# A change to a kernel

A Trainium2 kernel in raw Bass. Each change is traced through the code before it is run; then its result is given, and at the end why.

## The inputs

From the reference program:

~~~python
kernel_name = 'mk_seq_postln_d1_jaxref_r8_7f47a7'
~~~

The reference program's inputs, by name, type and shape:

~~~text
L0_attn_x_BSE: float32 [4, 1024, 128]
L0_attn_w_q: float32 [128, 16, 64]
L0_attn_w_k: float32 [128, 16, 64]
L0_attn_w_v: float32 [128, 16, 64]
L0_attn_w_o: float32 [128, 16, 64]
L0_ffn_W_exp: float32 [128, 512]
L0_ffn_b_exp: float32 [512]
L0_ffn_up_weights: float32 [9, 256, 2, 2]
L0_ffn_up_bias: float32 [512]
L0_ffn_down_weights: float32 [9, 256, 2, 2]
L0_ffn_W_con: float32 [512, 128]
L0_ffn_b_con: float32 [128]
L0_ffn_down_bias: float32 [128]
~~~

## The kernel

This version passes the check below. Parts that the changes do not touch are left out, as marked.

~~~python
from contextlib import ExitStack
import concourse.bass as bass
from concourse import mybir
from concourse.alu_op_type import AluOpType as ALU
ACT = mybir.ActivationFunctionType
F32 = mybir.dt.float32
F32R = mybir.dt.float32r
AX_X = mybir.AxisListType.X
P = 128
B, S, D = 4, 1024, 128
H, K = 16, 64
PAIRS = H // 2
UNITS = B * PAIRS
TILES = S // P
CH = 512
CHUNKS = S // CH
TPC = CH // P
HID = 512
HT = HID // P
STAGES = 9
EPS = 1e-5
LOWEST = -3.0e38
STEPS = [(qc, kt) for qc in range(CHUNKS) for kt in range(TPC * (qc + 1))]
NS = len(STEPS)
START = [max(0, kt * P - qc * CH) for qc, kt in STEPS]
DIAG = [kt >= TPC * qc for qc, kt in STEPS]
ND = sum(DIAG)
ADDS = [kt > 0 for _, kt in STEPS]
NA = sum(ADDS)
LAG = 2
PRING = 3
# ... lines 32 to 37 left out
MAXES = [("max", ((h, 0, 0), (h, 1, 0))) for h in range(2)]
# ... lines 39 to 61 left out
NSC = 2
assert 2 * NS % NSC == 0
class At:
# ... lines 65 to 70 left out
    def bank(self):
# ... lines 72 to 75 left out
    def value(self):
        v = 0
        if self.b is not None and self.cb:
            v = self.b * self.cb
        if self.j is not None and self.cj:
# ... lines 81 to 98 stand in the diff
        def sb(name, shape, dt=F32):
            return ctx.enter_context(nc.sbuf_tensor(name, shape, dt))
        def sem(name):
            return ctx.enter_context(nc.semaphore(name))
        X = sb("X", [P, B * TILES, D])
        XTH = sb("XTH", [P, B * S], F32R)
        XTL = sb("XTL", [P, B * S], F32R)
        WQKV = sb("WQKV", [P, 3, H * K])
        WOT = sb("WOT", [P, PAIRS, D])
        OT = sb("OT", [P, PAIRS, S])
        QH = sb("QH", [P, 2, 2, S], F32R)
        QL = sb("QL", [P, 2, 2, S], F32R)
        KHL = sb("KHL", [P, 2, 2, S], F32R)
        KH1 = sb("KH1", [P, 2, 2, S], F32R)
        PR = sb("PR", [P, PRING, 2, CH])
        SUM = sb("SUM", [P, CHUNKS, 2, CH])
        VP = sb("VP", [P, 2, TILES, 2 * K])
        VT = sb("VT", [P, CHUNKS, CH])
        WST = sb("WST", [P, 2, 3, P], F32R)
        CMASK = sb("CMASK", [P, CH])
        IDN = sb("IDN", [P, P])
        ONES = sb("ONES", [P, K])
        R0 = sb("R0", [P, CH])
        R = sb("R", [P, CH])
        MP = sb("MP", [P, 2 * TILES, 2])
        NEGM = sb("NEGM", [P, 2 * TILES])
        NROW = sb("NROW", [2 * TILES, P], F32R)
        MV = sb("MV", [P, B * TILES, 2])
# ... lines 127 to 168 stand in the diff
        qk_hi = sem("qk_hi")
        dup_landed = [sem("dup_landed0"), sem("dup_landed1")]
        ln_made, recip_made, inverse_made = sem("ln_made"), sem("recip_made"), sem("inverse_made")
        negm_made, nrow_made, m_landed = sem("negm_made"), sem("nrow_made"), sem("m_landed")
        scores_ready, exp_done, mask_done = sem("scores_ready"), sem("exp_done"), sem("mask_done")
# ... lines 174 to 184 stand in the diff
            return At(par, PAIRS, 2, b, j)
        def work_base(b, j, par):
            first = j is None and par == 0
            return At(len(PREFETCH) + NF * par - (not first), PER_BATCH, 2 * NF, b, j)
        def fillers(first):
            n, made = 0, []
            for s, fs in enumerate(FILL):
                for f in fs:
                    if first and f == ("norm", 1, 1):
# ... lines 194 to 197 left out
        def next_tokens(b, j, par):
# ... lines 199 to 202 left out
            return ((b * PAIRS + j * 2 + (par + 1)) // PAIRS % B) * S
        def pair_col(j, par, ahead):
            if j is None:
                return (par + ahead) % PAIRS * P
            return ((j * 2 + (par + ahead)) % PAIRS) * P
        def keys_of(part, qt):
            lo = part * CH
            return lo, min(CH, (qt + 1) * P - lo)
        def prob(s, n=None):
            qc, kt = STEPS[s]
            n = CH - START[s] if n is None else n
            return SUM[:, qc, :, 0:n] if kt == 0 else PR[:, s % PRING, :, 0:n]
        block = ctx.enter_context(nc.Block())
        @block.sync
        def _(sp):
# ... lines 218 to 238 stand in the diff
                    cols = slice(c * CH, (c + 1) * CH)
                    sp.wait_ge(qk_hi, (f_unit.times(2 * CHUNKS) + (2 * c + 1)).value())
                    for h, src, dst in ((0, A, Bh), (1, Bh, A)):
                        sp.dma_start(QH[dst, par, h, cols].bitcast(F32), QH[src, par, h, cols].bitcast(F32))\
                            .then_inc(dup_landed[c], 16)
                    sp.wait_ge(qk_hi, (f_unit.times(2 * CHUNKS) + (2 * c + 2)).value())
                    for h, half in ((0, A), (1, Bh)):
                        sp.dma_start(KH1[half, par, h, cols].bitcast(F32), KHL[half, par, h, cols].bitcast(F32))\
                            .then_inc(dup_landed[c], 16)
            def rows(par, f_unit):
                copies(par, f_unit)
                sp.wait_ge(nrow_made, (f_unit + 1).value())
                for h in range(2):
                    row = K if h == 0 else 0
                    dst = QL[row:row + 1, par, h, :].rearrange("a (t c) -> a t c", t=TILES)
                    sp.dma_start(dst.bitcast(F32), NROW[h * TILES:(h + 1) * TILES, :].bitcast(F32)).then_inc(m_landed, 16)
            rows(0, At(0))
            with sp.Fori(0, B) as b:
                for par in range(2):
                    rows(1 - par, unit_at(b, None, par) + 1)
                with sp.Fori(1, PAIRS // 2) as j:
                    for par in range(2):
                        rows(1 - par, unit_at(b, j, par) + 1)
# ... lines 262 to 272 stand in the diff
            nc.gpsimd.memset(CMASK[:], 0.0).then_inc(pool_self, 1)
            pool.wait_ge(pool_self, 1)
            nc.gpsimd.affine_select(out=IDN[:], in_=IDN[:], compare_op=ALU.not_equal, fill=1.0, base=0,
                                    pattern=[[-1, P]], channel_multiplier=1).then_inc(idn_set, 1)
            pool.wait_ge(pool_self, 2)
# ... lines 278 to 297 stand in the diff
                    return
                pool.wait_ge(exp_done, (unit.times(2 * NS) + (2 * s + 2 + EXP_CREDIT)).value())
                pool.sem_inc(pool_passed, 1)
                tri = prob(s, P)
                nc.gpsimd.affine_select(out=tri, in_=tri, compare_op=ALU.is_ge, fill=fill, base=0,
                                        pattern=[[0, 2], [1, P]], channel_multiplier=-1).then_inc(mask_done, 1)
            def add(unit, s):
# ... lines 305 to 309 left out
                else:
                    pool.wait_ge(exp_done, (unit.times(2 * NS) + (2 * s + 2 + EXP_CREDIT)).value())
                pool.wait_ge(pv_done, (unit.times(NS) + (FIRST_OF[qc] + 1 + PV_CREDIT)).value())
                pool.wait_ge(add_done, (unit.times(NA) + (adds_until(s) + ADD_CREDIT)).value())
                total = SUM[:, qc, :, START[s]:]
                nc.gpsimd.tensor_tensor(total, total, prob(s), ALU.add).then_inc(add_done, 1)
            def window(b, j, par, first):
                unit = unit_at(b, j, par)
                for s in range(NS):
                    mask(unit, s)
                    if s > 0:
                        add(unit, s - 1)
                add(unit, NS - 1)
            with pool.Fori(0, B) as b:
                for par in range(2):
                    window(b, None, par, par == 0)
# ... lines 326 to 362 stand in the diff
                return WORK[at.bank()]
            def evacuated(at):
                pe.wait_ge(work_free[at.bank()], (at.uses() + 1).value())
            def filler(f, at, unit, nxt, tokens, numbers):
                w = take_work(at)
                if f[0] == "proj":
                    _, n, c = f
                    if f == ("proj", 0, 0):
                        pe.wait_ge(weights_lo, (unit + 2).value())
                    cols = bass.ds(tokens + c * CH, CH)
                    nc.tensor.matmul(w[:, :], WST[:, 0, n, :], XTH[:, cols], start=True, stop=False)
                    nc.tensor.matmul(w[:, :], WST[:, 1, n, :], XTH[:, cols], start=False, stop=False)
                    t = nc.tensor.matmul(w[:, :], WST[:, 0, n, :], XTL[:, cols], start=False, stop=True)
                elif f[0] == "vt":
                    c = f[1]
                    evacuated(numbers[("proj", 2, c)])
                    for i in range(TPC):
                        t = nc.tensor.transpose(w[:, i * P:(i + 1) * P], VT[:, c, i * P:(i + 1) * P], IDN[:])
                elif f[0] == "max":
# ... lines 382 to 388 left out
                    for h, qt, part in pieces:
                        lo, n = keys_of(part, qt)
# ... lines 391 to 400 left out
            def norm(f, w, unit):
                _, qc, before = f
                pe.wait_ge(add_done, ((unit + -before).times(NA) + (adds_until(LAST_OF[qc] + 1) + ADD_CREDIT)).value())
# ... lines 404 to 406 left out
            def scores(unit, par, s, between):
                qc, kt = STEPS[s]
                q0, n = qc * CH + START[s], CH - START[s]
                for h in range(2):
                    use = 2 * s + h
                    dst = SC[use % NSC][:, 0:n]
                    pe.wait_ge(exp_done, (unit.times(2 * NS) + (use + 1)).value())
# ... lines 414 to 421 left out
            def pv(unit, par, s):
                qc, kt = STEPS[s]
                n = CH - START[s]
                if kt == 0:
                    pe.wait_ge(o_free, (unit.times(CHUNKS) + (qc + 1)).value())
                if DIAG[s]:
                    pe.wait_ge(mask_done, (unit.times(ND) + diags_until(s + 1)).value())
                else:
                    pe.wait_ge(exp_done, (unit.times(2 * NS) + (2 * s + 2 + EXP_CREDIT)).value())
# ... lines 431 to 434 left out
                t.then_inc(pv_done, 1)
            def window(b, j, par, first):
# ... lines 437 to 439 left out
                for s in range(NS):
# ... lines 441 to 449 left out
                    elif not first:
                        pv(unit + -1, 1 - par, NS + s - LAG)
                    fill(len(mine))
            def flush(b):
                unit = At(PAIRS - 1, PAIRS, 0, b)
                for s in range(NS - LAG, NS):
                    pv(unit, 1, s)
                at = At(len(PREFETCH) + PAIRS * NF - 1, PER_BATCH, 0, b)
                norm(("norm", 1, 0), take_work(at), unit)
                pe.wait_ge(o_free, At((PAIRS - 1) * CHUNKS + CHUNKS + O_CREDIT, PAIRS * CHUNKS, 0, b).value())
                tile = 0
                for tiles in OUT_TILES:
                    at = at + 1
                    w = take_work(at)
                    for i in range(tiles):
                        tok = (tile + i) * P
                        for pr in range(PAIRS):
                            t = nc.tensor.matmul(w[:, i * P:(i + 1) * P], OT[:, pr, tok:tok + P], WOT[:, pr, :],
# ... lines 468 to 477 stand in the diff
                with pe.Fori(1, PAIRS // 2) as j:
# ... lines 479 to 496 stand in the diff
                if g >= 2:
                    pe.wait_ge(h2_made, g - 1)
                for i in range(TPC):
                    for t_ in range(HT):
                        t = nc.tensor.matmul(WORK[g % 2][:, i * P:(i + 1) * P], G[g % 2][:, t_, i * P:(i + 1) * P],
# ... lines 502 to 509 stand in the diff
        @block.scalar
        def _(act):
            def hi(dst, src):
                return nc.scalar.activation(dst, src, ACT.Copy)
            def stage_weights(col):
# ... lines 515 to 525 stand in the diff
                if f[0] == "proj":
                    _, n, c = f
                    act.wait_ge(work_ready, (at + 1).value())
                    cols = slice(c * CH, (c + 1) * CH)
                    A, Bh = slice(0, K), slice(K, P)
                    if n == 2:
                        hi(VT[:, c, :], w[:, :]).then_inc(free, 1)
                        return
                    T = QH if n == 0 else KHL
                    hi(T[A, nxt, 0, cols], w[A, :])
                    hi(T[Bh, nxt, 1, cols], w[Bh, :]).then_inc(qk_hi, 1)
                elif f[0] == "vt":
                    c = f[1]
                    act.wait_ge(work_ready, (at + 1).value())
                    if c == 0 and not (at.b is None):
                        act.wait_ge(pv_done, (unit.times(NS) + PV_CREDIT).value())
                    hi(VP[:, nxt, c * TPC:(c + 1) * TPC, :], w[:, :].rearrange("p (t k) -> p t k", t=TPC))\
                        .then_inc(free, 1)
                elif f[0] == "norm":
                    _, qc, back = f
                    norms = (unit + -back).times(CHUNKS) + qc
# ... lines 547 to 550 left out
                    nc.scalar.activation(R0[:, :], R0[:, :], ACT.Exp, scale=-1.0).then_inc(recip_made, 1)
            def exp(unit, s, h):
                qc, kt = STEPS[s]
                n, use = CH - START[s], 2 * s + h
                act.wait_ge(scores_ready, (unit.times(2 * NS) + (use + 1)).value())
                if h == 0 and kt == 0:
                    act.wait_ge(o_free, (unit.times(CHUNKS) + (qc + 1)).value())
# ... lines 558 to 564 stand in the diff
                for s in range(NS):
                    exp(unit, s, 0)
                    mine = [(f, n) for at, f, n in queue if at == s]
                    for i, (f, n) in enumerate(mine):
                        evacuate(f, base + n, unit, 1 - par)
                        if f == ("proj", 2, 1):
                            stage_weights(pair_col(j, par, 2))
                        if i == 0:
                            exp(unit, s, 1)
                    if not mine:
                        exp(unit, s, 1)
            act.wait_ge(rows_set, 1)
            for n, f in enumerate(PREFETCH):
# ... lines 578 to 583 stand in the diff
                with act.Fori(1, PAIRS // 2) as j:
                    for par in range(2):
# ... lines 586 to 603 stand in the diff
            def link(op):
                links[0] += 1
                op.then_inc(dve_self, 1)
# ... lines 607 to 649 stand in the diff
            stage_low(0, At(1))
            for cr, n in ((exp_done, EXP_CREDIT), (pv_done, PV_CREDIT), (o_free, O_CREDIT)):
                dve.sem_inc(cr, n)
            def consume(f, at, unit, nxt, pair=None):
                w = WORK[at.bank()]
                free = work_free[at.bank()]
                if f[0] == "proj" and f[1] < 2:
                    _, n, c = f
                    done = {(0, 0): 1, (1, 0): 2, (0, 1): 3, (1, 1): 4}[(n, c)]
                    dve.wait_ge(qk_hi, ((unit + 1).times(4) + done).value())
                    cols = slice(c * CH, (c + 1) * CH)
                    A, Bh = slice(0, K), slice(K, P)
                    if n == 0:
                        lo(QL[A, nxt, 0, cols], w[A, :], QH[A, nxt, 0, cols])
                        op = lo(QL[Bh, nxt, 1, cols], w[Bh, :], QH[Bh, nxt, 1, cols])
                    else:
                        lo(KHL[Bh, nxt, 0, cols], w[A, :], KHL[A, nxt, 0, cols])
                        op = lo(KHL[A, nxt, 1, cols], w[Bh, :], KHL[Bh, nxt, 1, cols])
                    op.then_inc(free, 1)
                elif f[0] == "max":
                    pieces = f[1]
                    dve.wait_ge(work_ready, (at + 1).value())
                    dve.sem_inc(dve_passed, 1)
# ... lines 673 to 688 left out
                elif f[0] == "mt":
# ... lines 690 to 692 left out
                    nc.vector.tensor_copy(NROW[:, :], w[0:2 * TILES, 0:P]).then_inc(nrow_made, 1)
                    dve.wait_ge(nrow_made, (unit + 2).value())
                    dve.sem_inc(free, 1)
                elif f[0] == "norm":
                    _, qc, back = f
                    norms = (unit + -back).times(CHUNKS) + qc
                    dve.wait_ge(recip_made, (norms + 1).value())
                    nc.vector.tensor_tensor(R[:, :], w[:, :], R0[:, :], ALU.mult).then_inc(free, 1)
                    dve.wait_ge(free, (at.uses() + 1).value())
                    nc.vector.scalar_tensor_tensor(R[:, :], R[:, :], 2.0, R0[:, :], ALU.subtract,
                                                   ALU.mult).then_inc(inverse_made, 1)
                    dve.wait_ge(inverse_made, (norms + 1).value())
                    dst = OT[:, bass.ds(pair, 1), qc * CH:(qc + 1) * CH].rearrange("p a c -> p (a c)")
                    nc.vector.tensor_tensor(dst, O[qc][:, :], R[:, :], ALU.mult).then_inc(o_free, 1)
            def window(b, j, par, first):
                unit, base = unit_at(b, j, par), work_base(b, j, par)
                mine = par if j is None else j * 2 + par
                queue = fillers(first)
                for i in reversed(range(len(queue) - 1)):
                    if queue[i][1][0] == "norm":
                        queue[i], queue[i + 1] = queue[i + 1], queue[i]
# ... lines 714 to 726 stand in the diff
                with dve.Fori(1, PAIRS // 2) as j:
                    for par in range(2):
                        window(b, j, par, False)
                at = At(len(PREFETCH) + PAIRS * NF - 1, PER_BATCH, 0, b)
                unit = At(PAIRS - 1, PAIRS, 0, b)
                consume(("norm", 1, 0), at, unit, 0, pair=PAIRS - 1)
                first = 0
                for tiles in OUT_TILES:
                    at = at + 1
                    dve.wait_ge(work_ready, (at + 1).value())
                    xs = X[:, bass.ds(b * TILES + first, tiles), :]
                    w = WORK[at.bank()][:, 0:tiles * P].rearrange("p (t d) -> p t d", t=tiles)
                    nc.vector.tensor_tensor(xs, w, xs, ALU.add).then_inc(work_free[at.bank()], 1)
                    dve.wait_ge(work_free[at.bank()], (at.uses() + 1).value())
                    dve.sem_inc(dve_passed, 1)
                    for i in range(tiles):
                        nc.vector.bn_stats(BS[:, i, :], X[:, bass.ds(b * TILES + (first + i), 1), :]
                                           .rearrange("p a d -> p (a d)")).then_inc(h1_added, 1)
                    dve.wait_ge(h1_added, b * TILES + (first + tiles))
                    dve.sem_inc(dve_passed, 1)
                    for i in range(tiles):
                        nc.vector.bn_aggr(MVT[:, i, :], BS[:, i, :]).then_inc(aggregated, 1)
                    dve.wait_ge(aggregated, b * TILES + (first + tiles))
# ... lines 750 to 763 stand in the diff
                nc.vector.tensor_tensor(xs, WORK[g % 2][:, :].rearrange("p (t d) -> p t d", t=TPC), xs,
                                        ALU.add).then_inc(h2_made, 1)
                dve.wait_ge(h2_made, g + 1)
                for i in range(TPC):
                    nc.vector.bn_stats(BS[:, i, :], X[:, g * TPC + i, :]).then_inc(h1_added, 1)
# ... lines 769 to 793 stand in the diff
_OUTS = [((B, S, D), "float32")]
def kernel(**inputs):
    import numpy as _np
    import concourse.bacc as _bacc
# ... lines 798 to 801 left out
    for name in _INS:
        a = _np.ascontiguousarray(inputs[name])
        arrays[f"in_{name}_dram"] = a
        args.append(nc.dram_tensor(f"in_{name}_dram", a.shape, _mybir.dt.from_np(a.dtype), kind="ExternalInput").ap())
    for i, (shape, dtype) in enumerate(_OUTS):
        dt = _mybir.dt.from_np(_np.dtype(dtype))
        args.append(nc.dram_tensor(f"out_{i}_dram", shape, dt, kind="ExternalOutput").ap())
# ... lines 809 to 812 left out
~~~

## The check

Each version is built for the chip and then run in the instruction-level simulator with its race detector on. The run must end, and the outputs must be finite and agree with the reference within bounds. A version can fail by a data race, a semaphore race, a deadlock, NaN or inf, wrong values, a read of memory that it has not written, or a refusal by the build. The simulator fills memory that was never written with NaN and refuses most reads of bytes that still belong to an earlier tile.

## Change 1, to the kernel above

~~~diff
--- before.py
+++ after.py
@@ -81,18 +81,16 @@
             v = self.j * self.cj + v
         v = v + self.c
         return v
-def butterfly_stage(eng, y, first, second, w, stage, rows):
+def butterfly_op(eng, y, scratch, w, stage, rows, part):
     s = 2 ** stage
     pairs = y.rearrange("p (n i s) -> p n s i", i=2, s=s)
     w = w.rearrange("p (n s o i) -> p n s o i", s=s, o=2, i=2)
-    shape = "p (n s o) -> p n s o"
-    f, g = first.rearrange(shape, s=s, o=2), second.rearrange(shape, s=s, o=2)
-    n = HID // 2 // s
-    def product(dst, i):
-        src = pairs[:, :, :, i:i + 1].broadcast_to([y.shape[0], n, s, 2])
-        wt = w[:, :, :, :, i] if rows else w[:, :, :, i, :]
-        return eng.tensor_tensor(dst, src, wt, ALU.mult)
-    return [lambda: product(f, 0), lambda: product(g, 1), lambda: eng.tensor_tensor(pairs, f, g, ALU.add)]
+    sides = [scratch[:, i * HID:(i + 1) * HID].rearrange("p (n s o) -> p n s o", s=s, o=2) for i in range(2)]
+    if part == 2:
+        return eng.tensor_tensor(pairs, sides[0], sides[1], ALU.add)
+    src = pairs[:, :, :, part:part + 1].broadcast_to([y.shape[0], HID // 2 // s, s, 2])
+    wt = w[:, :, :, :, part] if rows else w[:, :, :, part, :]
+    return eng.tensor_tensor(sides[part], src, wt, ALU.mult)
 def post_norm_layer(nc, x, w_q, w_k, w_v, w_o, W_exp, b_exp, up_w, up_b, down_w, W_con, b_con, down_b, out):
     ctx = ExitStack()
     with ctx:
@@ -127,42 +125,42 @@
         MVT = sb("MVT", [P, TPC, 2])
         BS = sb("BS", [P, TPC, 6])
         RSTD = sb("RSTD", [P, B * TILES])
+        HALF = sb("HALF", [P, B * TILES])
         W1 = sb("W1", [P, HID])
         W2 = sb("W2", [P, HT, D])
         BC = sb("BC", [P, D])
         BIAS1 = sb("BIAS1", [P, HT])
-        EPST = sb("EPST", [P, 1])
-        WST_SLOTS = 8
-        stage_w = OT[:, :, :]
+        stage_w = [OT[:, i, :] for i in range(PAIRS)] + [VP[:, 1].rearrange("p t k -> p (t k)")]
         w_raw = PR[:, :, :, :].rearrange("p a h c -> p (a h c)")
         wo_nat = w_raw[:, 0:1024]
         wcon_nat = w_raw[:, 1024:1536].rearrange("p (t d) -> p t d", t=HT)
-        w2t = w_raw[:, 1536:2048]
-        bias_rows = w_raw[0:1, 2048:3072]
+        up_b_row = w_raw[0:1, 2048:2048 + HID]
         fly = SUM[:, :, :, :].rearrange("p a h c -> p (a h c)")
-        fly_a, fly_b = fly[:, 0:HID], fly[:, HID:2 * HID]
-        rfly_a, rfly_b = fly[0:1, 2 * HID:3 * HID], fly[0:1, 3 * HID:4 * HID]
-        down_row = VT[:, 0, 0:D]
+        up_scratch, row_scratch = fly[:, 0:2 * HID], fly[0:1, 2 * HID:4 * HID]
+        down_row = w_raw[:, 2560:2560 + D]
         BROW = R[0:1, :]
+        late_w = [WQKV[:, i, :] for i in range(3)] + [VP[:, i].rearrange("p t k -> p (t k)") for i in range(2)]
+        late_w += [PR[:, i].rearrange("p h c -> p (h c)") for i in range(3)] + [WQKV[:, 0, :]]
+        down_scratch = SUM[:, 0].rearrange("p h c -> p (h c)")
+        w2t = W2[:, :, :].rearrange("p t d -> p (t d)")
         ot_flat = OT[:, :, :].rearrange("p a s -> p (a s)")
         x1T = [ot_flat[:, i * CH:(i + 1) * CH] for i in range(2)]
         G = [ot_flat[:, (2 + HT * i) * CH:(2 + HT * i + HT) * CH].rearrange("p (t c) -> p t c", t=HT) for i in range(2)]
         SC = [ctx.enter_context(nc.psum_tensor(f"SC{i}", [P, CH], F32)) for i in range(NSC)]
         O = [ctx.enter_context(nc.psum_tensor(f"O{i}", [P, CH], F32)) for i in range(2)]
         WORK = [ctx.enter_context(nc.psum_tensor(f"WORK{i}", [P, CH], F32)) for i in range(NWORK)]
-        in_x, in_w, in_mlp = [sem("in_x0"), sem("in_x1")], sem("in_w"), sem("in_mlp")
-        stage_in = [sem(f"stage_in{i}") for i in range(WST_SLOTS)]
-        stage_used, stage_used_row = sem("stage_used"), sem("stage_used_row")
+        in_x, in_w = [sem("in_x0"), sem("in_x1")], sem("in_w")
+        in_exp, in_wo, in_con, in_b, in_bc = sem("in_exp"), sem("in_wo"), sem("in_con"), sem("in_b"), sem("in_bc")
+        stage_in = [sem(f"stage_in{i}") for i in range(STAGES)]
+        up_done, down_done = sem("up_done"), sem("down_done")
         consts_set = sem("consts_set")
-        rows_set = sem("rows_set")
+        rows_set, ones_rows_set, bc_made = sem("rows_set"), sem("ones_rows_set"), sem("bc_made")
         idn_set = sem("idn_set")
         pool_passed, dve_passed = sem("pool_passed"), sem("dve_passed")
         pool_self, dve_self = sem("pool_self"), sem("dve_self")
-        xt_made, xt_hi, xt_lo = sem("xt_made"), sem("xt_hi"), sem("xt_lo")
-        wt_made, wt_copied = sem("wt_made"), sem("wt_copied")
-        w2t_made, w2_made, w2_copied = sem("w2t_made"), sem("w2_made"), sem("w2_copied")
-        brow_made, bias_made, bias_copied = sem("brow_made"), sem("bias_made"), sem("bias_copied")
-        wq_scaled = sem("wq_scaled")
+        laid_made, laid_copied, xt_hi = sem("laid_made"), sem("laid_copied"), sem("xt_hi")
+        half_set, eps_added = sem("half_set"), sem("eps_added")
+        brow_made, rstd_made, w2_made, w2_copied = sem("brow_made"), sem("rstd_made"), sem("w2_made"), sem("w2_copied")
         weights_hi, weights_lo = sem("weights_hi"), sem("weights_lo")
         work_ready = sem("work_ready")
         work_free = [sem(f"work_free{i}") for i in range(NWORK)]
@@ -174,11 +172,13 @@
         pv_done, add_done, o_free = sem("pv_done"), sem("add_done"), sem("o_free")
         h1_added, stats_made = sem("h1_added"), sem("stats_made")
         aggregated = sem("aggregated")
-        var_ready, std_made = sem("var_ready"), sem("std_made")
         x1_made, x1t_made, x1t_copied = sem("x1_made"), sem("x1t_made"), sem("x1t_copied")
         hid_ready, gelu_done, y_ready, h2_made = sem("hid_ready"), sem("gelu_done"), sem("y_ready"), sem("h2_made")
         out_made, out_stored = sem("out_made"), sem("out_stored")
         EXP_CREDIT, PV_CREDIT, ADD_CREDIT, O_CREDIT = NSC, PRING, PRING, 2
+        LAY = [("x", g) for g in range(B * CHUNKS)] + [("wo", g) for g in range(CHUNKS)] + [("con", 0)]
+        lay_banks = [SC[0][:, :], SC[1][:, :], O[0][:, :], O[1][:, :]]
+        hid_banks = [SC[0][:, :], SC[1][:, :], WORK[2][:, :], WORK[3][:, :]]
         x_tiles = x.rearrange("b (t p) d -> p (b t) d", p=P)
         out_tiles = out.rearrange("b (t p) d -> p (b t) d", p=P)
         def unit_at(b, j, par):
@@ -218,21 +218,20 @@
             sp.dma_start(X[:, 0:TILES, :], x_tiles[:, 0:TILES, :]).then_inc(in_x[0], 16)
             for n, w in enumerate((w_q, w_k, w_v)):
                 sp.dma_start(WQKV[:, n, :], w.rearrange("e h k -> e (h k)")).then_inc(in_w, 16)
-            sp.dma_start(X[:, TILES:, :], x_tiles[:, TILES:, :]).then_inc(in_x[1], 16)
-            sp.dma_start(wo_nat, w_o.rearrange("e h k -> e (h k)")).then_inc(in_w, 16)
-            sp.dma_start(W1[:, :], W_exp).then_inc(in_mlp, 16)
-            sp.dma_start(wcon_nat, W_con.rearrange("(t p) d -> p t d", p=P)).then_inc(in_mlp, 16)
-            sp.dma_start(BROW[:, :], b_exp.rearrange("(a n) -> a n", a=1)).then_inc(in_mlp, 16)
-            sp.dma_start(bias_rows[:, 0:HID], up_b.rearrange("(a n) -> a n", a=1)).then_inc(in_mlp, 16)
-            sp.dma_start(BC[:, :], b_con.rearrange("(a n) -> a n", a=1).broadcast_to([P, D])).then_inc(in_mlp, 16)
-            sp.dma_start(down_row, down_b.rearrange("(a n) -> a n", a=1).broadcast_to([P, D])).then_inc(in_mlp, 16)
-            for n in range(2 * STAGES):
-                w, st = (up_w, n) if n < STAGES else (down_w, 2 * STAGES - 1 - n)
-                if n >= WST_SLOTS:
-                    sp.wait_ge(stage_used, n - WST_SLOTS + 1)
-                    sp.wait_ge(stage_used_row, min(n - WST_SLOTS + 1, STAGES))
+            sp.dma_start(R[0:1, :], b_exp.rearrange("(a n) -> a n", a=1)).then_inc(in_b, 16)
+            sp.dma_start(up_b_row, up_b.rearrange("(a n) -> a n", a=1)).then_inc(in_b, 16)
+            sp.dma_start(W1[:, :], W_exp).then_inc(in_exp, 16)
+            def stage_weights(w, st, dst, done):
                 src = w[st:st + 1].rearrange("a k i o -> a (k i o)").broadcast_to([P, 2 * HID])
-                sp.dma_start(stage_w[:, n % WST_SLOTS, :], src).then_inc(stage_in[n % WST_SLOTS], 16)
+                sp.dma_start(dst, src).then_inc(done, 16)
+            for st in range(STAGES):
+                stage_weights(up_w, st, stage_w[st], stage_in[st])
+                if st == STAGES // 2:
+                    sp.dma_start(X[:, TILES:, :], x_tiles[:, TILES:, :]).then_inc(in_x[1], 16)
+            sp.dma_start(wo_nat, w_o.rearrange("e h k -> e (h k)")).then_inc(in_wo, 16)
+            sp.dma_start(wcon_nat, W_con.rearrange("(t p) d -> p t d", p=P)).then_inc(in_con, 16)
+            sp.dma_start(BC[:, :], b_con.rearrange("(a n) -> a n", a=1).broadcast_to([P, D])).then_inc(in_bc, 16)
+            sp.dma_start(down_row, down_b.rearrange("(a n) -> a n", a=1).broadcast_to([P, D])).then_inc(in_bc, 16)
             def copies(par, f_unit):
                 A, Bh = slice(0, K), slice(K, P)
                 for c in range(CHUNKS):
@@ -262,11 +261,19 @@
             sp.wait_ge(m_landed, 32 * (UNITS + 1))
             for c in range(CHUNKS):
                 sp.wait_ge(dup_landed[c], 64 * (UNITS + 1))
-            for n in range(B):
-                sp.wait_ge(out_made, (n + 1) * TILES)
-                sp.dma_start(out_tiles[:, n * TILES:(n + 1) * TILES, :],
-                             X[:, n * TILES:(n + 1) * TILES, :]).then_inc(out_stored, 16)
-            sp.wait_ge(out_stored, 16 * B)
+            sp.wait_ge(weights_lo, UNITS + 2)
+            for n in range(STAGES):
+                if n == 3:
+                    sp.wait_ge(pv_done, NS * UNITS + PV_CREDIT)
+                    sp.wait_ge(add_done, NA * UNITS + ADD_CREDIT)
+                if n == STAGES - 1:
+                    sp.wait_ge(down_done, 3)
+                stage_weights(down_w, STAGES - 1 - n, late_w[n], stage_in[n])
+            for g in range(B * CHUNKS):
+                sp.wait_ge(out_made, (g + 1) * TPC)
+                sp.dma_start(out_tiles[:, g * TPC:(g + 1) * TPC, :],
+                             X[:, g * TPC:(g + 1) * TPC, :]).then_inc(out_stored, 16)
+            sp.wait_ge(out_stored, 16 * B * CHUNKS)
         @block.gpsimd
         def _(pool):
             nc.gpsimd.memset(IDN[:], 0.0).then_inc(pool_self, 1)
@@ -278,20 +285,24 @@
             nc.gpsimd.affine_select(out=CMASK[:, CH - P:], in_=CMASK[:, CH - P:], compare_op=ALU.is_ge, fill=LOWEST,
                                     base=0, pattern=[[-1, P]], channel_multiplier=1).then_inc(consts_set, 1)
             nc.gpsimd.memset(ONES[:], 1.0).then_inc(consts_set, 1)
-            nc.gpsimd.memset(EPST[:], EPS).then_inc(consts_set, 1)
+            nc.gpsimd.memset(HALF[:], -0.5).then_inc(half_set, 1)
+            pool.wait_ge(half_set, 1)
+            nc.gpsimd.memset(KH1[K:P, :, 0, :].bitcast(F32), 1.0).then_inc(ones_rows_set, 1)
+            pool.wait_ge(ones_rows_set, 1)
+            nc.gpsimd.memset(KH1[0:K, :, 1, :].bitcast(F32), 1.0).then_inc(ones_rows_set, 1)
+            pool.wait_ge(ones_rows_set, 2)
             pool.sem_inc(add_done, ADD_CREDIT)
             pool_n = 2
-            pool.wait_ge(in_mlp, 16 * 6)
+            pool.wait_ge(in_b, 32)
             for st in range(STAGES):
-                pool.wait_ge(stage_in[st % WST_SLOTS], 16 * (st // WST_SLOTS + 1))
-                ops = butterfly_stage(nc.gpsimd, BROW[:, :], rfly_a, rfly_b, stage_w[0:1, st % WST_SLOTS, :], st, True)
-                for n, op in enumerate(ops):
-                    op().then_inc(pool_self, 1)
+                pool.wait_ge(stage_in[st], 16)
+                for part in range(3):
+                    butterfly_op(nc.gpsimd, BROW[:, :], row_scratch, stage_w[st][0:1], st, True, part)\
+                        .then_inc(pool_self, 1)
                     pool_n += 1
-                    if n > 0:
+                    if part > 0:
                         pool.wait_ge(pool_self, pool_n)
-                pool.sem_inc(stage_used_row, 1)
-            nc.gpsimd.tensor_tensor(BROW[:, :], BROW[:, :], bias_rows[:, 0:HID], ALU.add).then_inc(brow_made, 1)
+            nc.gpsimd.tensor_tensor(BROW[:, :], BROW[:, :], up_b_row, ALU.add).then_inc(brow_made, 1)
             fill = nc.gpsimd.to_reg(0.0)
             def mask(unit, s):
                 if not DIAG[s]:
@@ -326,37 +337,50 @@
                 with pool.Fori(1, PAIRS // 2) as j:
                     for par in range(2):
                         window(b, j, par, False)
+            deviations = [0]
+            def deviation(lo, hi):
+                rs = RSTD[:, lo:hi]
+                nc.gpsimd.tensor_scalar(rs, MV[:, lo:hi, 1], EPS, None, ALU.add).then_inc(eps_added, 1)
+                deviations[0] += 1
+                pool.wait_ge(eps_added, deviations[0])
+                nc.gpsimd.tensor_tensor(rs, rs, HALF[:, 0:hi - lo], ALU.pow).then_inc(rstd_made, 1)
+            pool.wait_ge(pv_done, NS * UNITS + PV_CREDIT)
+            for n in range(STAGES):
+                if n == 6:
+                    pool.wait_ge(half_set, 1)
+                    pool.wait_ge(stats_made, B * TILES)
+                    deviation(0, B * TILES)
+                pool.wait_ge(stage_in[n], 32)
+                for part in range(3):
+                    butterfly_op(nc.gpsimd, w2t, down_scratch, late_w[n], STAGES - 1 - n, False, part)\
+                        .then_inc(down_done, 1)
+                    if part > 0:
+                        pool.wait_ge(down_done, 3 * n + part + 1)
+            for g in range(B * CHUNKS):
+                pool.wait_ge(x1_made, (g + 1) * TPC)
+                pool.wait_ge(stats_made, (B * CHUNKS + g + 1) * TPC)
+                deviation(g * TPC, (g + 1) * TPC)
         @block.tensor
         def _(pe):
+            def lay(n):
+                what, g = LAY[n]
+                if what == "x":
+                    pe.wait_ge(in_x[g >= CHUNKS], 16)
+                    tiles = [X[:, g * TPC + i, :] for i in range(TPC)]
+                elif what == "wo":
+                    pe.wait_ge(in_wo, 16)
+                    tiles = [wo_nat[:, (g * TPC + i) * P:(g * TPC + i + 1) * P] for i in range(TPC)]
+                else:
+                    pe.wait_ge(in_con, 16)
+                    tiles = [wcon_nat[:, i, :] for i in range(HT)]
+                if n >= 4:
+                    pe.wait_ge(laid_copied, n - 3)
+                for i, tile in enumerate(tiles):
+                    t = nc.tensor.transpose(lay_banks[n % 4][:, i * P:(i + 1) * P], tile, IDN[:])
+                t.then_inc(laid_made, 1)
             pe.wait_ge(idn_set, 1)
-            banks = [SC[0][:, :], SC[1][:, :], WORK[2][:, :], WORK[3][:, :]]
-            for g in range(B * CHUNKS):
-                pe.wait_ge(in_x[g >= CHUNKS], 16)
-                if g >= 4:
-                    pe.wait_ge(xt_lo, g - 3)
-                for i in range(TPC):
-                    t = nc.tensor.transpose(banks[g % 4][:, i * P:(i + 1) * P], X[:, g * TPC + i, :], IDN[:])
-                t.then_inc(xt_made, 1)
-            pe.wait_ge(in_w, 64)
-            for g in range(2):
-                for i in range(TPC):
-                    n = g * TPC + i
-                    t = nc.tensor.transpose(O[g][:, i * P:(i + 1) * P], wo_nat[:, n * P:(n + 1) * P], IDN[:])
-                t.then_inc(wt_made, 1)
-            pe.wait_ge(in_mlp, 16 * 6)
-            pe.wait_ge(wt_copied, 1)
-            for i in range(HT):
-                t = nc.tensor.transpose(O[0][:, i * P:(i + 1) * P], wcon_nat[:, i, :], IDN[:])
-            t.then_inc(w2t_made, 1)
-            pe.wait_ge(wt_copied, 4)
-            for i in range(HT):
-                t = nc.tensor.transpose(O[1][:, i * P:(i + 1) * P], w2t[:, i * P:(i + 1) * P], IDN[:])
-            t.then_inc(w2_made, 1)
-            pe.wait_ge(brow_made, 1)
-            for i in range(HT):
-                t = nc.tensor.matmul(O[0][:, i:i + 1], BROW[:, i * P:(i + 1) * P], ONES[0:1, 0:1], start=True, stop=True)
-            t.then_inc(bias_made, 1)
-            pe.wait_ge(w2_copied, 2)
+            for n in range(CHUNKS):
+                lay(n)
             def take_work(at):
                 if not (at.b is None and at.c < NWORK):
                     pe.wait_ge(work_free[at.bank()], at.uses().value())
@@ -468,10 +492,19 @@
                                                  start=pr == 0, stop=pr == PAIRS - 1)
                     t.then_inc(work_ready, 1)
                     tile += tiles
-            pe.wait_ge(xt_lo, B * CHUNKS)
-            pe.wait_ge(consts_set, 3)
+            pe.wait_ge(laid_copied, CHUNKS)
             for n, f in enumerate(PREFETCH):
                 filler(f, At(n), At(-1), 0, 0, {g: At(m) for m, g in enumerate(PREFETCH)})
+            for n in range(CHUNKS, len(LAY)):
+                lay(n)
+            pe.wait_ge(consts_set, 2)
+            pe.wait_ge(brow_made, 1)
+            for i in range(HT):
+                t = nc.tensor.matmul(lay_banks[len(LAY) % 4][:, i:i + 1], BROW[:, i * P:(i + 1) * P], ONES[0:1, 0:1],
+                                     start=True, stop=True)
+            t.then_inc(laid_made, 1)
+            pe.wait_ge(ones_rows_set, 2)
+            pe.wait_ge(laid_copied, len(LAY) + 1)
             with pe.Fori(0, B) as b:
                 for par in range(2):
                     window(b, None, par, par == 0)
@@ -479,18 +512,19 @@
                     for par in range(2):
                         window(b, j, par, False)
                 flush(b)
-            def up(g):
+            def transpose_x1(g):
                 for i in range(TPC):
                     pe.wait_ge(x1_made, g * TPC + i + 1)
                     if i == 0 and g >= 2:
                         pe.wait_ge(x1t_copied, g - 1)
                     t = nc.tensor.transpose(O[g % 2][:, i * P:(i + 1) * P], X[:, g * TPC + i, :], IDN[:])
                 t.then_inc(x1t_made, 1)
+            def up(g):
                 pe.wait_ge(x1t_copied, g + 1)
                 for t_ in range(HT):
                     if g > 0:
                         pe.wait_ge(gelu_done, (g - 1) * HT + t_ + 1)
-                    nc.tensor.matmul(banks[t_], W1[:, t_ * P:(t_ + 1) * P], x1T[g % 2], start=True,
+                    nc.tensor.matmul(hid_banks[t_], W1[:, t_ * P:(t_ + 1) * P], x1T[g % 2], start=True,
                                      stop=True).then_inc(hid_ready, 1)
             def down(g):
                 pe.wait_ge(gelu_done, (g + 1) * HT)
@@ -502,8 +536,17 @@
                                              W2[:, t_, :], start=t_ == 0, stop=t_ == HT - 1)
                 t.then_inc(y_ready, 1)
             pe.wait_ge(stats_made, B * TILES)
+            transpose_x1(0)
             for g in range(B * CHUNKS):
                 up(g)
+                if g + 1 < B * CHUNKS:
+                    transpose_x1(g + 1)
+                if g == 1:
+                    pe.wait_ge(down_done, 3 * STAGES)
+                    for i in range(HT):
+                        t = nc.tensor.transpose(WORK[1][:, i * P:(i + 1) * P], w2t[:, i * P:(i + 1) * P], IDN[:])
+                    t.then_inc(w2_made, 1)
+                    pe.wait_ge(w2_copied, 1)
                 if g > 0:
                     down(g - 1)
             down(B * CHUNKS - 1)
@@ -515,11 +558,12 @@
                 w = hi(WST[:, 0, :, :], WQKV[:, :, bass.ds(col, P)])
                 w.then_inc(weights_hi, 1)
             nc.scalar.preload_act_table_set("natural_log_exp_and_others")
-            banks = [SC[0][:, :], SC[1][:, :], WORK[2][:, :], WORK[3][:, :]]
-            for g in range(B * CHUNKS):
-                act.wait_ge(xt_made, g + 1)
-                hi(XTH[:, g * CH:(g + 1) * CH], banks[g % 4]).then_inc(xt_hi, 1)
-            act.wait_ge(wq_scaled, 1)
+            def lay(n):
+                act.wait_ge(laid_made, n + 1)
+                hi(XTH[:, n * CH:(n + 1) * CH], lay_banks[n % 4]).then_inc(xt_hi, 1)
+            for n in range(CHUNKS):
+                lay(n)
+            act.wait_ge(in_w, 48)
             stage_weights(0)
             def evacuate(f, at, unit, nxt):
                 w, free = WORK[at.bank()], work_free[at.bank()]
@@ -558,7 +602,8 @@
                 elif h == 0:
                     act.wait_ge(pv_done, (unit.times(NS) + (s + 1 - PRING + PV_CREDIT)).value())
                     act.wait_ge(add_done, (unit.times(NA) + (adds_until(s + 1 - PRING) + ADD_CREDIT)).value())
-                nc.scalar.activation(prob(s)[:, h, :], SC[use % NSC][:, 0:n], ACT.Exp).then_inc(exp_done, 1)
+                nc.scalar.activation(prob(s)[:, h, :], SC[use % NSC][:, 0:n], ACT.Exp,
+                                     scale=K ** -0.5).then_inc(exp_done, 1)
             def window(b, j, par, first):
                 unit, base = unit_at(b, j, par), work_base(b, j, par)
                 queue = fillers(first)
@@ -578,6 +623,8 @@
                 evacuate(f, At(n), At(-1), 0)
                 if f == ("proj", 2, 1):
                     stage_weights(P)
+            for n in range(CHUNKS, B * CHUNKS):
+                lay(n)
             with act.Fori(0, B) as b:
                 for par in range(2):
                     window(b, None, par, par == 0)
@@ -586,18 +633,13 @@
                         window(b, j, par, False)
                 evacuate(("norm", 1, 0), At(len(PREFETCH) + PAIRS * NF - 1, PER_BATCH, 0, b),
                          At(PAIRS - 1, PAIRS, 0, b), 0)
-            def deviation(n):
-                act.wait_ge(var_ready, n)
-                nc.scalar.activation(RSTD[:, :], MV[:, :, 1], ACT.Sqrt, bias=EPST[:, 0:1]).then_inc(std_made, 1)
-            deviation(1)
             for g in range(B * CHUNKS):
                 for t_ in range(HT):
                     act.wait_ge(hid_ready, g * HT + t_ + 1)
                     if t_ == 0 and g >= 2:
                         act.wait_ge(y_ready, g - 1)
-                    nc.scalar.activation(G[g % 2][:, t_, :], banks[t_], ACT.Gelu,
+                    nc.scalar.activation(G[g % 2][:, t_, :], hid_banks[t_], ACT.Gelu,
                                          bias=BIAS1[:, t_:t_ + 1]).then_inc(gelu_done, 1)
-            deviation(2)
         @block.vector
         def _(dve):
             links = [0]
@@ -607,43 +649,35 @@
                 dve.wait_ge(dve_self, links[0])
             def lo(dst, src, hi_part):
                 return nc.vector.tensor_tensor(dst, src, hi_part.bitcast(F32), ALU.subtract)
-            dve.wait_ge(in_w, 64)
-            nc.vector.tensor_scalar(WQKV[:, 0, :], WQKV[:, 0, :], K ** -0.5, None, ALU.mult).then_inc(wq_scaled, 1)
-            nc.vector.memset(KH1[K:P, :, 0, :].bitcast(F32), 0.0)
-            nc.vector.memset(KH1[0:K, :, 1, :].bitcast(F32), 0.0)
             nc.vector.memset(QL[K:P, :, 0, :].bitcast(F32), 0.0)
-            link(nc.vector.memset(QL[0:K, :, 1, :].bitcast(F32), 0.0))
-            nc.vector.memset(KH1[K:K + 1, :, 0, :].bitcast(F32), 1.0)
-            nc.vector.memset(KH1[0:1, :, 1, :].bitcast(F32), 1.0)
+            nc.vector.memset(QL[0:K, :, 1, :].bitcast(F32), 0.0)
             nc.vector.memset(MP[:], LOWEST).then_inc(rows_set, 1)
-            banks = [SC[0][:, :], SC[1][:, :], WORK[2][:, :], WORK[3][:, :]]
-            for g in range(B * CHUNKS):
-                dve.wait_ge(xt_hi, g + 1)
-                lo(XTL[:, g * CH:(g + 1) * CH], banks[g % 4], XTH[:, g * CH:(g + 1) * CH]).then_inc(xt_lo, 1)
-            for g in range(2):
-                dve.wait_ge(wt_made, g + 1)
-                nc.vector.tensor_scalar(WOT[:, g * TPC:(g + 1) * TPC, :], O[g][:, :].rearrange("p (t d) -> p t d", t=TPC),
-                                        -1.0, None, ALU.mult).then_inc(wt_copied, 1)
-            dve.wait_ge(w2t_made, 1)
-            link(nc.vector.tensor_copy(w2t, O[0][:, :]))
-            dve.wait_ge(in_mlp, 16 * 6)
-            link(nc.vector.tensor_tensor(BC[:, :], BC[:, :], down_row, ALU.add))
-            for n in range(2 * STAGES):
-                dve.wait_ge(stage_in[n % WST_SLOTS], 16 * (n // WST_SLOTS + 1))
-                is_up = n < STAGES
-                target = W1[:, :] if is_up else w2t
-                ops = butterfly_stage(nc.vector, target, fly_a, fly_b, stage_w[:, n % WST_SLOTS, :],
-                                      n if is_up else 2 * STAGES - 1 - n, is_up)
-                ops[0]()
-                link(ops[1]())
-                op = ops[2]()
-                op.then_inc(stage_used, 1)
-                dve.wait_ge(stage_used, n + 1)
-            dve.sem_inc(wt_copied, 2)
-            dve.wait_ge(w2_made, 1)
-            nc.vector.tensor_copy(W2[:, :, :], O[1][:, :].rearrange("p (t d) -> p t d", t=HT)).then_inc(w2_copied, 1)
-            dve.wait_ge(bias_made, 1)
-            nc.vector.tensor_copy(BIAS1[:, :], O[0][:, 0:HT]).then_inc(w2_copied, 1)
+            def lay(n):
+                what, g = LAY[n]
+                bank = lay_banks[n % 4]
+                if what == "x":
+                    dve.wait_ge(xt_hi, n + 1)
+                    op = lo(XTL[:, g * CH:(g + 1) * CH], bank, XTH[:, g * CH:(g + 1) * CH])
+                else:
+                    dve.wait_ge(laid_made, n + 1)
+                    if what == "wo":
+                        op = nc.vector.tensor_scalar(WOT[:, g * TPC:(g + 1) * TPC, :],
+                                                     bank.rearrange("p (t d) -> p t d", t=TPC), -1.0, None, ALU.mult)
+                    else:
+                        op = nc.vector.tensor_copy(w2t, bank)
+                op.then_inc(laid_copied, 1)
+            def compose_up(n):
+                st, part = n // 3, n % 3
+                if n == 0:
+                    dve.wait_ge(in_exp, 16)
+                if part == 0:
+                    dve.wait_ge(stage_in[st], 16)
+                if n > 0 and part != 1:
+                    dve.wait_ge(up_done, n)
+                butterfly_op(nc.vector, W1[:, :], up_scratch, stage_w[st], st, True, part).then_inc(up_done, 1)
+            for n in range(CHUNKS):
+                lay(n)
+            dve.wait_ge(in_w, 48)
             def stage_low(col, staged):
                 dve.wait_ge(weights_hi, staged.value())
                 lo(WST[:, 1, :, :], WQKV[:, :, bass.ds(col, P)], WST[:, 0, :, :]).then_inc(weights_lo, 1)
@@ -714,13 +748,25 @@
                 for s, f, n in queue:
                     back = f[2] if f[0] == "norm" else 0
                     consume(f, base + n, unit, 1 - par, pair=mine - back)
-                    if f == ("proj", 2, 1):
+                    if f == MAXES[0]:
                         stage_low(pair_col(j, par, 2), unit + 3)
-            dve.wait_ge(consts_set, 3)
+            dve.wait_ge(consts_set, 1)
+            composed = 0
             for n, f in enumerate(PREFETCH):
                 consume(f, At(n), At(-1), 0)
                 if f == ("proj", 2, 1):
                     stage_low(P, At(2))
+                if n >= 4 and composed < 3 * STAGES:
+                    compose_up(composed)
+                    composed += 1
+            for n in range(composed, 3 * STAGES):
+                compose_up(n)
+            for n in range(CHUNKS, len(LAY)):
+                lay(n)
+            dve.wait_ge(in_bc, 32)
+            nc.vector.tensor_tensor(BC[:, :], BC[:, :], down_row, ALU.add).then_inc(bc_made, 1)
+            dve.wait_ge(laid_made, len(LAY) + 1)
+            nc.vector.tensor_copy(BIAS1[:, :], lay_banks[len(LAY) % 4][:, 0:HT]).then_inc(laid_copied, 1)
             with dve.Fori(0, B) as b:
                 for par in range(2):
                     window(b, None, par, par == 0)
@@ -750,14 +796,10 @@
                     nc.vector.tensor_copy(MV[:, bass.ds(b * TILES + first, tiles), :], MVT[:, 0:tiles, :])\
                         .then_inc(stats_made, tiles)
                     first += tiles
-            def rstd(n):
-                dve.wait_ge(stats_made, n * B * TILES)
-                dve.sem_inc(var_ready, 1)
-                dve.wait_ge(std_made, n)
-                link(nc.vector.reciprocal(RSTD[:, :], RSTD[:, :]))
-            def normalise(t, done):
-                nc.vector.tensor_scalar(X[:, t, :], X[:, t, :], MV[:, t, 0:1], RSTD[:, t:t + 1],
-                                        ALU.subtract, ALU.mult).then_inc(done, 1)
+            def normalise(g, done):
+                for t in range(g * TPC, (g + 1) * TPC):
+                    nc.vector.tensor_scalar(X[:, t, :], X[:, t, :], MV[:, t, 0:1], RSTD[:, t:t + 1],
+                                            ALU.subtract, ALU.mult).then_inc(done, 1)
             def residual(g):
                 dve.wait_ge(y_ready, g + 1)
                 xs = X[:, g * TPC:(g + 1) * TPC, :]
@@ -769,25 +811,35 @@
                 dve.wait_ge(h1_added, (B * CHUNKS + g + 1) * TPC)
                 for i in range(TPC):
                     nc.vector.bn_aggr(MV[:, g * TPC + i, :], BS[:, i, :]).then_inc(stats_made, 1)
-            rstd(1)
-            for i in range(TPC):
-                normalise(i, x1_made)
-            for g in range(B * CHUNKS):
+            def copy_x1t(g):
                 dve.wait_ge(x1t_made, g + 1)
                 nc.vector.tensor_copy(x1T[g % 2], O[g % 2][:, :]).then_inc(x1t_copied, 1)
+                xs = X[:, g * TPC:(g + 1) * TPC, :]
+                bc = BC[:, :].rearrange("p (a d) -> p a d", a=1).broadcast_to([P, TPC, D])
+                link(nc.vector.tensor_tensor(xs, xs, bc, ALU.add))
+            def result(g):
+                dve.wait_ge(rstd_made, 1 + g + 1)
+                normalise(g, out_made)
+            dve.wait_ge(rstd_made, 1)
+            dve.wait_ge(bc_made, 1)
+            normalise(0, x1_made)
+            normalise(1, x1_made)
+            copy_x1t(0)
+            for g in range(B * CHUNKS):
                 if g + 1 < B * CHUNKS:
-                    for i in range(TPC):
-                        normalise((g + 1) * TPC + i, x1_made)
-                for i in range(TPC):
-                    t = g * TPC + i
-                    op = nc.vector.tensor_tensor(X[:, t, :], X[:, t, :], BC[:, :], ALU.add)
-                link(op)
+                    copy_x1t(g + 1)
+                if g + 2 < B * CHUNKS:
+                    normalise(g + 2, x1_made)
+                if g == 1:
+                    dve.wait_ge(w2_made, 1)
+                    nc.vector.tensor_copy(w2t, WORK[1][:, :]).then_inc(w2_copied, 1)
                 if g > 0:
                     residual(g - 1)
+                if g > 1:
+                    result(g - 2)
             residual(B * CHUNKS - 1)
-            rstd(2)
-            for t in range(B * TILES):
-                normalise(t, out_made)
+            result(B * CHUNKS - 2)
+            result(B * CHUNKS - 1)
 _INS = ["L0_attn_x_BSE", "L0_attn_w_q", "L0_attn_w_k", "L0_attn_w_v", "L0_attn_w_o", "L0_ffn_W_exp", "L0_ffn_b_exp",
         "L0_ffn_up_weights", "L0_ffn_up_bias", "L0_ffn_down_weights", "L0_ffn_W_con", "L0_ffn_b_con",
         "L0_ffn_down_bias"]
~~~

### Trace

1. Hunks in order.
 - `butterfly_op` replaces `butterfly_stage` and takes one scratch buffer and a part 0..2.
 - Aliases: `stage_w` is OT's 8 rows plus VP[:,1]; `late_w` is WQKV, VP and PR; `down_scratch` is SUM[:,0]; `w2t` is W2; `lay_banks` is SC0, SC1, O0, O1. HALF is new and EPST is gone.
 - Sync: per-tensor load semaphores, up stages loaded at start, down stages after attention, stores per group of 4 tiles.
 - Pool: HALF and the KH1 ones rows, the bias row butterfly, then the down butterflies and `deviation` by pow.
 - PE: `lay(n)` over LAY (8 x + 2 wo + 1 con = 11), split around PREFETCH; then the bias matmul into `lay_banks[11 % 4]`; reordered MLP.
 - ACT: `lay`, `scale=K ** -0.5` in exp, `deviation` dropped.
 - DVE: `lay`, `compose_up`, moved `stage_low`, per-group `normalise`/`result`.

2. Butterfly shapes. `scratch[:, i * HID:(i + 1) * HID]` needs 1024 columns. `up_scratch` is SUM 0:1024, `row_scratch` is row 0 at 1024:2048, and `down_scratch` is 2*512. The up and row scratches are disjoint. Nine stage buffers of 1024 columns exist in both lists (8+1; 3+2+3+1).

3. Does `compose_up` order its dependent parts? For n=0 there is only `in_exp` and `stage_in[0]`. n=1 has no `up_done` wait and writes the other scratch half. n=2 waits `up_done` 2, so both products are complete. n=3 waits 3, so W1 is updated. n=26 waits 26. Each dependent part is ordered.

4. Are staged weights overwritten while Pool still reads row 0? Pool finishes with `brow_made`, PE waits for it before the bias matmul, and DVE waits `laid_made` 12 before any window. The parts of OT, R, SUM, PR and VP[:,1] that Pool uses are next overwritten in windows, all behind `pe.wait_ge(laid_copied, len(LAY) + 1)` or that DVE wait. This holds.

5. KH1's padding rows become all ones instead of one row of ones. They would multiply QL's padding rows, which are zero except for the NROW row, so the padding terms stay zero. PE waits `ones_rows_set` 2 before the windows. The scores and max operand lines are left out, so nothing is claimed about other reads.

6. The Q scale moves from WQKV to the exp. Scores and row maxima are now both unscaled, and exp(scale*(s-m)) matches the former value. `wq_scaled` goes, and ACT and DVE wait `in_w` 48, the total of three DMAs. Consistent.

7. Bank recycling in `lay`. The rule is `if n >= 4: pe.wait_ge(laid_copied, n - 3)`. DVE increments `laid_copied` once per lay, so copy n brings it to n+1. n=4 reuses SC0 and waits 1, so copy 0 is done. n=7 reuses O1 and waits 4, so copy 3 is done. n=10 reuses O0 and waits 7, so copies 0..6 are done.

8. The next PSUM write is the bias matmul, in slot 11: `lay_banks[len(LAY) % 4][:, i:i + 1]`, which is bank 3, O[1], columns 0..3. Its last user is n=7, the x group 7 transposes. DVE reads that with `lo(XTL[...], bank, XTH[...])`, and its copy makes `laid_copied` 8. ACT reads it in `hi(XTH[...], lay_banks[n % 4])`. By the pattern the bias needs `laid_copied` 8.

9. Which waits precede the matmul on PE? After lay(10) there are `pe.wait_ge(consts_set, 2)` and `pe.wait_ge(brow_made, 1)`. The largest `laid_copied` value awaited so far is 7. `pe.wait_ge(laid_copied, len(LAY) + 1)` stands after the bias matmul, too late for it.

10. Could `brow_made` imply copy 7 transitively? Pool reaches it through `in_b`, `stage_in[st]` and its own `pool_self`, `half_set` and `ones_rows_set`; none of these depends on DVE's lay. `consts_set` is Pool's too. `in_wo` and `in_con` are DMA arrivals. PE order only covers PE's own transposes. ACT's `hi` of slot 7 precedes DVE's `lo` through `xt_hi`, but PE waits for neither.

11. Is the overlap realistic? DVE does every `compose_up` first, then lays 2..10 in order. PE passes lay(10)'s wait the moment copy 6 completes; DVE then starts copy 7 of 512 columns. PE issues four transposes into O0 and, if `brow_made` has arrived, four tiny matmuls into O1. Nothing makes DVE finish first. If Pool is late the overlap may vanish in time, but the accesses stay unordered: a PE write against a VectorE read of the same bytes. The Trainium skill's PSUM page says the chip does not arbitrate a TensorE write against a read in one bank and quadrant; it raises a collision, and colliding readers mostly get wrong data.

12. Remaining places. `stage_low` moves to MAXES[0] and waits `unit + 3` on `weights_hi`; the increment count is still one per window, ending at UNITS+2, the value sync awaits. FILL is left out, so its placement cannot be checked.

13. Late weights: WQKV slots follow `weights_lo` UNITS+2, VP and PR slots follow all `pv_done` and `add_done`, and the reuse of WQKV[:,0] follows `down_done` 3, the end of stage 0. Pool waits `stage_in[n]` 32, a second 16 on a semaphore whose first 16 was long consumed.

14. SUM[:,0] as down scratch: the flush norm is `("norm", 1, 0)`, which concerns qc=1, and Pool waits the last `pv_done` first. The norm operand lines are left out.

15. MLP cycle check. PE: transpose 0, up 0, transpose 1, up 1, transpose 2, then w2. DVE: normalise 0 and 1, copy 0, copy 1, normalise 2, copy 2, normalise 3, w2 copy, residual 0. Transpose 2 needs `x1_made` 12 and `x1t_copied` 1, both met earlier. Pool's first `deviation` needs only `stats_made` 32. For g=7, `rstd_made` 9 follows residual 7's statistics. No cycle appears.

16. `tensor_tensor(..., ALU.pow)` on Pool has SBUF operands of equal shape; the Trainium skill does not say whether Pool takes pow, which leaves a small doubt about a refusal.

17. Weighing: the missing order on O[1] between lay 7's DVE read and the bias matmul is present on every schedule and comes before the first window. The forecast is a data race on that PSUM bank.

Verdict before the run: it fails with a data race (chance of passing: 6 in 100).

### Result

The version failed with a data race.

~~~text
PsumBankConflict: PSUM bank conflict (core 0): PE WRITE(O1) and the earlier Activation READ(O1) both use PSUM bank 3, partitions 0-31, and nothing orders them: the earlier instruction is Activation instruction #22 and engine PE is only synchronized with Activation instructions through #21.
Prior Instruction I-2840 : ACT Activation wait:S[laid_made]>=8 out=[dt.float32r@XTH_set+3584:[[4096, 128], [1, 512]]] in=[dt.float32@O1_set:[[512, 128], [1, 512]], 0, 1, 0] func=ActivationFunctionType.Copy  update:S[xt_hi]++1
Current Instruction I-1112 :  PE Matmult wait:S[brow_made]>=1 out=[dt.float32@O1_set:[[512, 128], [1, 1]]] in=[dt.float32@ONES_set:[[64, 1], [1, 1]], dt.float32@R_set:[[512, 1], [1, 128]]] start_tensor_calc=True stop_tensor_calc=True tile_size=(32, 128) tile_position=(0, 0) 
~~~

## Trying a fix

Steps 8 to 10 found this fault. Conflicting partner is ACT's `hi` rather than DVE's `lo`: `XTH_set+3584` is 7 * 512, so `laid_made` >= 8 marks slot 7 in `O1`, bank 3. The bias matmul, waiting only `brow_made` >= 1, needs `laid_copied` 8, which follows both reads.

~~~diff
--- before.py
+++ after.py
@@ -500,4 +500,5 @@
             pe.wait_ge(consts_set, 2)
             pe.wait_ge(brow_made, 1)
+            pe.wait_ge(laid_copied, len(LAY) - 3)
             for i in range(HT):
                 t = nc.tensor.matmul(lay_banks[len(LAY) % 4][:, i:i + 1], BROW[:, i * P:(i + 1) * P], ONES[0:1, 0:1],
~~~

Slot 7's `lo` waits `xt_hi` 8 and then makes `laid_copied` 8, so the new wait orders both readers before the matmul. DVE reaches that count without the bias result, so no cycle arises. The 12 awaited before the windows still stands. Remaining doubt lies in later code the first run never reached: the moved `stage_low`, the late weights and `ALU.pow` values. Chance of passing: 77 in 100.

The patched version passed the check.

The patched version passed, so the run confirms the added wait; it was not run on a chip. The patch cures the fault and gives up only the overlap of the bias matmul with copy 7. Two phrases need correcting. "rather than DVE's `lo`": that read was unordered too. "waiting only `brow_made` >= 1": PE had also awaited `consts_set` 2 and `laid_copied` 7. The printed code shows no second place to mend.

## Why change 1 failed

The deciding rule is that one engine's read of a PSUM bank and another engine's write to it in the same 32-partition quadrant must be ordered; it stands in the message and on the Trainium skill's PSUM page. Before the change the bias went into `O[0]` behind `wt_copied` 4, which DVE raised after its linked copy out of `O[0]`.

On a chip, accesses that overlap would raise a collision and mostly give the reader wrong data; not run.

The trace in hindsight. The forecast was right, and steps 8 to 11 decided it. Step 11 pairs the matmul with "a VectorE read"; the message names ACT's read, which step 8 had also listed, and both were unordered.

Step 15 is false in "Pool's first `deviation` needs only `stats_made` 32": it also waits `half_set` 1, and follows `pv_done` and six down stages with `stage_in` 32. No cycle results. Step 1's "per-tensor load semaphores" is also too strong: `in_w` counts three loads, and `in_b` and `in_bc` count two each. Its "down stages after attention" is too strong as well: the first three down loads wait for `weights_lo` but not for the last `pv_done`, which sync awaits only at `n == 3`.

Step 12's "one per window" rests on the left-out FILL, and steps 5 and 14 admit unseen lines. Step 16's doubt about pow is settled for build and simulator by the patched version, which passed; that settles nothing about a chip.

To carry over. When a ring of PSUM banks gets one more user written outside its helper, give that user the helper's own release wait for its slot number, unless a semaphore already awaited implies it.
